# A change to a kernel

A Trainium2 kernel in raw Bass. Each change is traced through the code before it is run; then its result is given, and at the end why.

## The inputs

From the reference program:

~~~python
kernel_name = 'mk_macaron_d1_jaxref_r8_247ae2'
_drawn_inputs = setup_inputs
def setup_inputs(seed: int=0):
    np.random.seed(seed)
    _w = jnp.asarray
    def _L0_attn_setup():
        import jax, jax.numpy as jnp
        import numpy as np
        N_HEAD = 16
        def _phi(x):
            return jax.nn.silu(x) + 1.0
        key = jax.random.key(seed)
        ks = jax.random.split(key, 8)
        B, T, D = (8, 512, 128)
        s = 0.02
        return {'x': jax.random.normal(ks[0], (B, T, D), jnp.float32), 'Wq': jax.random.normal(ks[1], (D, D), jnp.float32) * s, 'bq': jax.random.normal(ks[2], (D,), jnp.float32) * s, 'Wk': jax.random.normal(ks[3], (D, D), jnp.float32) * s, 'Wv': jax.random.normal(ks[4], (D, D), jnp.float32) * s, 'bv': jax.random.normal(ks[5], (D,), jnp.float32) * s, 'Wo': jax.random.normal(ks[6], (D, D), jnp.float32) * s, 'bo': jax.random.normal(ks[7], (D,), jnp.float32) * s}
    _L0_attn_in = _L0_attn_setup()
    def _L0_ffn_setup():
        import jax, jax.numpy as jnp
        import numpy as np
        B, S, H = (2, 256, 128)
        E_ROUTED = 8
        TOP_K = 2
        I = 256
        key = jax.random.key(seed)
        ks = jax.random.split(key, 9)
        s = 0.02
        return {'x': jax.random.normal(ks[0], (B, S, H), dtype=jnp.float32), 'shared_gate': jax.random.normal(ks[1], (I, H), dtype=jnp.float32) * s, 'shared_up': jax.random.normal(ks[2], (I, H), dtype=jnp.float32) * s, 'shared_down': jax.random.normal(ks[3], (H, I), dtype=jnp.float32) * s, 'gate_w': jax.random.normal(ks[4], (E_ROUTED, H, I), dtype=jnp.float32) * s, 'up_w': jax.random.normal(ks[5], (E_ROUTED, H, I), dtype=jnp.float32) * s, 'down_w': jax.random.normal(ks[6], (E_ROUTED, I, H), dtype=jnp.float32) * s, 'router_w': jax.random.normal(ks[7], (E_ROUTED, H), dtype=jnp.float32) * s, 'routing_bias': jnp.zeros((E_ROUTED,), dtype=jnp.float32)}
    _L0_ffn_in = _L0_ffn_setup()
    _d = {'L0_attn_x': _L0_attn_in['x'], 'L0_attn_Wq': _L0_attn_in['Wq'], 'L0_attn_bq': _L0_attn_in['bq'], 'L0_attn_Wk': _L0_attn_in['Wk'], 'L0_attn_Wv': _L0_attn_in['Wv'], 'L0_attn_bv': _L0_attn_in['bv'], 'L0_attn_Wo': _L0_attn_in['Wo'], 'L0_attn_bo': _L0_attn_in['bo'], 'L0_ffn_shared_gate': _L0_ffn_in['shared_gate'], 'L0_ffn_shared_up': _L0_ffn_in['shared_up'], 'L0_ffn_shared_down': _L0_ffn_in['shared_down'], 'L0_ffn_gate_w': _L0_ffn_in['gate_w'], 'L0_ffn_up_w': _L0_ffn_in['up_w'], 'L0_ffn_down_w': _L0_ffn_in['down_w'], 'L0_ffn_router_w': _L0_ffn_in['router_w'], 'L0_ffn_routing_bias': _L0_ffn_in['routing_bias']}
    _x0 = _d['L0_attn_x']
    _d['L0_attn_x'] = jax.random.normal(jax.random.fold_in(jax.random.key(seed), 1), (32, 256, 128), dtype=_x0.dtype)
    del _x0
    return _d
def setup_inputs(seed=0):
    import zlib
    import numpy as np
    out = dict(_drawn_inputs(seed))
    spreads = {'L0_ffn_routing_bias': (0.0, 0.8)}
    factors = {'L0_attn_bq': 22.833,
     'L0_attn_bo': 8.0,
     'L0_ffn_shared_gate': 8.0,
     'L0_ffn_shared_up': 8.0,
     'L0_ffn_shared_down': 8.0,
     'L0_ffn_gate_w': 8.0,
     'L0_ffn_up_w': 8.0,
     'L0_ffn_down_w': 8.0,
     'L0_ffn_router_w': 8.0}
    for name, (base, spread) in spreads.items():
        noise = np.random.default_rng([zlib.crc32(name.encode()), seed]).standard_normal(out[name].shape)
        drawn = base * np.exp(spread * noise) if base else spread * noise
        out[name] = jnp.asarray(drawn.astype(out[name].dtype))
    for name, factor in factors.items():
        out[name] = (out[name] * factor).astype(out[name].dtype)
    return out
~~~

## The kernel

This version passes the check below. Parts that the changes do not touch are left out, as marked.

~~~python
from contextlib import ExitStack
import concourse.bass as bass
from concourse import mybir
F32 = mybir.dt.float32
F32R = mybir.dt.float32r
BF16 = mybir.dt.bfloat16
I32 = mybir.dt.int32
ALU = mybir.AluOpType
ACT = mybir.ActivationFunctionType
AX_X = mybir.AxisListType.X
P = 128
SUB = 4
TT = P * SUB
JS = 2
ROWS = P * JS
EXPERTS = 9
ROUTED = EXPERTS - 1
PICKS = 2
INNER = 256
HALVES = INNER // P
WIDE = 2 * INNER + HALVES * P
HEADS = 16
HEAD = P // HEADS
EPS = 1e-5
SCALE = float(HEAD) ** -0.25
Y_RING = 2
ROW_RING, ROWS_FIRST = 12, 6
OUT_RING = 12
NUMBER, WEIGHT = P, P + 1
ROW = P + 2
SEND_RING = 6
XT_RING = 4
SEND_TO_RING = 4
TILES = 16
BATCHES = (((0,), (1,)) + tuple((t, t + 1) for t in range(2, TILES, 2)),
           tuple((t,) for t in range(TILES)))
MOST = max(len(b) for b in BATCHES[0]) * SUB
BATCH_OF = [[b for b, ts in enumerate(bs) for _ in ts] for bs in BATCHES]
FFN, ATTN = "ffn", "attention"
LAG_T, LAG_G = 1, 2
ADD_AT = (42, 45, 48, 50, 53, 56, 58, 60, 63, 65)
AFTER_ADD = (5, ROW_RING)
LATE = len(ADD_AT)
NORM_AT = {52: (3, 0, 2), 53: (3, 2, 4), 55: (3, 4, 8), 56: (3, 8, 10), 62: (7, 0, 4), 63: (7, 4, 6), 67: (7, 6, 10)}
NEWTON = 1
BY_VECTOR = (2, 3)
LATE_TURN = {t: t - 7 for t in range(LATE, TILES)}
TURNS = range(-2, TILES + LAG_G + 1)
def norm_calls():
    calls = [[(FFN, 0, t) for t in ts] for ts in ((0,), (1,), (2, 3), (4, 5), (6, 7), (8, 9, 10, 11), (12, 13, 14, 15))]
    groups = [[(ATTN, 1, t) for t in range(t0, t0 + 4)] for t0 in range(0, TILES, 4)]
    calls += [items for items in groups if items[-1][2] < LATE]
    for t in range(TILES):
        calls.append([(FFN, 1, t)])
        calls += [items for items in groups if LATE_TURN.get(items[-1][2]) == t]
    return calls
NORMS = norm_calls()
NORM_OF = {item: (q, i) for q, items in enumerate(NORMS) for i, item in enumerate(items)}
WIDEST = max(len(items) for items in NORMS) * SUB
TRANSPOSED = [(FFN, 0, t) for t in range(TILES)] + [
    item for i in TURNS for item in ((ATTN, 1, i + 2), (FFN, 1, i - LAG_T)) if 0 <= item[2] < TILES]
TR = {item: m for m, item in enumerate(TRANSPOSED)}
PLAIN = {(kind, 1, t) for kind in (ATTN, FFN) for t in range(TILES)}
SPLIT_BEFORE = {item: sum(other not in PLAIN for other in TRANSPOSED[:m]) for m, item in enumerate(TRANSPOSED)}
ROUTE_STEPS = 26
LOGITS_READ, MASK_STEP, SAFE_STEP, RECIP_STEP, RANKS_READ = 2, 14, 17, 18, 20
NORM_STEPS, POWER_STEPS = 10, 2
POWER_AFTER = 4
STEPS_OF = [POWER_STEPS if items[0][:2] == (FFN, 1) and items[0][2] >= NEWTON else NORM_STEPS for items in NORMS]
STEPS_BEFORE = [sum(STEPS_OF[:q]) for q in range(len(NORMS) + 1)]
CUBIC = 5.0 / 3.0
HALF_RSQRT_MAGIC = float(0x5F3759DF - 0x400000)
OUT_OF_RANGE = -1e30
PAD_BLOCKS = 2 * ROUTED - 1
ROUND = 1.5 * 2.0 ** 23
FIRST_SLOTS, COUNTED = 17, 6
STEPS_A_TURN = 3
FIRST_STEPS, TABLE_STEPS = 19, 60
AHEAD, THEN, BEHIND = "ahead of the product", "then", "behind the shared expert"
TABLE_PIECES = ({"last tile": (1, 8), "dispatched": (8, 22), (0, AHEAD): (22, 29), (0, BEHIND): (29, 35), (1, THEN): (35, 41)},
                {"last tile": (1, 8), (0, AHEAD): (8, 16), (0, THEN): (16, 24), (1, AHEAD): (24, 27),
                 (2, THEN): (27, 31), (3, THEN): (31, 35), (4, THEN): (35, 39), (5, THEN): (39, 41)})
TWO_BANKS_FROM = 2 * TILES - 2
FULL_SLOTS, HALF_SLOTS = 65, 6
WARM_UP = 18
WRITTEN_OUT = 3
NORMALISE_FROM = 58
MIXED_AT = (19, 23, 27)
SLOTS = FULL_SLOTS + len(MIXED_AT)
MIXED_WEIGHTS_AFTER = (17, 20, 25)
FIRST_TABLE = 16
RESULTS_TILE = 12
def wait_count(eng, sem, value):
    if value > 0:
        eng.wait_ge(sem, value)
def macaron(nc, x_in, w_experts, router_wT, routing_bias, w_attn, bq, bv, bo, out):
    tokens = x_in.shape[0]
    tiles = TILES
    assert tokens == tiles * TT
    slots, entries = SLOTS, FULL_SLOTS + HALF_SLOTS
    assert entries == PICKS * tokens // ROWS + ROUTED - 1
    cells = tiles * ROUTED
# ... lines 103 to 106 left out
    x_rows = nc.dram_tensor("x_rows", (ROUTED * region + (ROUTED - 1) * ROWS, ROW), F32, kind="Internal").ap()
    y_rows = nc.dram_tensor("y_rows", (nobody + PAD_BLOCKS * ROWS, P), F32, kind="Internal").ap()
    y_tiles = y_rows[0:nobody].rearrange("(n w p s) d -> n p w (s d)", w=PICKS, p=P, s=SUB)
    with ExitStack() as ctx:
        def sb(name, shape, dt=F32):
            return ctx.enter_context(nc.sbuf_tensor(name, shape, dt))
        def bank(name):
            return ctx.enter_context(nc.psum_tensor(name, [P, 512], F32))
        def sem(name):
            return ctx.enter_context(nc.semaphore(name))
        def ring(n, name, shape, dt=F32):
            return [sb(f"{name}{i}", shape, dt) for i in range(n)]
        def sems(n, name):
            return [sem(f"{name}{i}") for i in range(n)]
        def two(name, shape, dt=F32):
            return ring(2, name, shape, dt)
# ... lines 123 to 139 left out
        before = sb("before", [P, P], BF16)
# ... lines 141 to 145 left out
        phi_q = two("phi_q", [P, TT])
        counting_i = phi_q[1][:].bitcast(I32)[:, 0:sum(widths)]
        counting = sb("counting", [P, sum(widths)])
        def part(a, i):
            return a[:, starts[i]:starts[i] + widths[i]]
# ... lines 151 to 164 left out
        send = ring(SEND_RING, "send", [P, PICKS, SUB, ROW])
        send_to = ring(SEND_TO_RING, "send_to", [P, PICKS, MOST], I32)
        number = sb("number", [P, PICKS, tiles * SUB], I32)
        rows = ring(ROW_RING, "rows", [P, JS, ROW])
        pad = sb("pad", [P, ROUTED, JS, ROW])
        y_pair = sb("y_pair", [P, 2, PICKS, TT])
# ... lines 171 to 199 left out
        slot_sum = sb("slot_sum", [P, 2])
        slot_int = sb("slot_int", [P, 2], I32)
        taken = sb("taken", [P, ROUTED])
        single = sb("single", [P, 4, 2 * ROUTED])
# ... lines 204 to 211 left out
        split_move = sb("split_move", [P, 1])
        is_half = sb("is_half", [P, 1])
        is_later = sb("is_later", [P, 1])
        half_pair = sb("half_pair", [P, 1])
        move_on = sb("move_on", [P, 1])
        second_rows = sb("second_rows", [P, 1])
        split_place = sb("split_place", [P, 1])
        row_table = sb("row_table", [1, entries], I32)
        w_table = sb("w_table", [1, entries], I32)
        pad_table = sb("pad_table", [1, ROUTED], I32)
        silu_g = two("silu_g", [P, TT])
        h = [two(f"h{i}_", [P, TT]) for i in range(2)]
        def send_pairs(f, t):
            return send[(f * tiles + t) % SEND_RING].rearrange("p w s d -> p (w s) d")
        def result_rows(f, s):
            return send_pairs(f, RESULTS_TILE + s % OUT_RING // 4)[:, JS * (s % 4):JS * (s % 4 + 1), 0:P]
        y_in = [y_pair[:, i] for i in range(Y_RING)]
        mixed_xT = phi_q[0][:, 0:ROWS]
        phi_k = [sb("phi_k", [P, SUB, P]), w_raw[1].rearrange("p (s d) -> p s d", s=SUB)]
        v_sb = [sb("v_sb", [P, SUB, P]), w_raw[0].rearrange("p (s d) -> p s d", s=SUB)]
        mixed_w = [w_raw, [phi_k[0].rearrange("p s d -> p (s d)"), v_sb[0].rearrange("p s d -> p (s d)")]]
        kv_sb = sb("kv_sb", [P, 2, P])
        kvo_sb = sb("kvo_sb", [P, 2, P])
        g_bank = [bank("g_bank0"), bank("g_bank1")]
        u_bank = [bank("u_bank0"), bank("u_bank1")]
        y_bank = [bank("y_bank0"), bank("y_bank1")]
        tr_bank, route_bank = bank("tr_bank"), bank("route_bank")
        slot_tr = [tr_bank, route_bank]
        shared_bank, rank_bank = y_bank
        def proj_bank(t, k):
            return (u_bank if (3 * t + k) % 2 else g_bank)[0 if t == 0 else 1]
        kv_bank, kvo_bank = rank_bank[:, 0:2 * P], rank_bank[:, 2 * P:4 * P]
        att_bank = shared_bank
        ranks_at = [rank_bank[:, 0:(MOST + 1) * ROUTED],
                    route_bank[:, 2 * MOST * ROUTED:(3 * MOST + 1) * ROUTED]]
        x_first, x_some, x_rest = sem("x_first"), sem("x_some"), sem("x_rest")
        router_loaded, attn_loaded, down_loaded = sem("router_loaded"), sem("attn_loaded"), sem("down_loaded")
        w_loaded = sems(2, "w_loaded")
        memsets, consts_ready, counted, pad_ready = sem("memsets"), sem("consts_ready"), sem("counted"), sem("pad_ready")
        counting_ready, cleared, pool_cleared = sem("counting_ready"), sem("cleared"), sem("pool_cleared")
        split_hi, split_lo = sem("split_hi"), sem("split_lo")
        bq_ready, ones_ready, bias_added = sem("bq_ready"), sem("ones_ready"), sem("bias_added")
        stats_done, norm_step, rstd_done = sem("stats_done"), sem("norm_step"), sem("rstd_done")
        xn_done, send_xn_done = sem("xn_done"), sem("send_xn_done")
# ... lines 256 to 263 left out
        shared_psum, shared_added = sem("shared_psum"), sem("shared_added")
        rows_loaded, slot_gu_done = sems(ROW_RING, "rows_loaded"), sem("slot_gu_done")
        slot_xT_psum, slot_hi_done, slot_lo_done = sem("slot_xT_psum"), sem("slot_hi_done"), sem("slot_lo_done")
        slot_g_psum, slot_u_psum = sem("slot_g_psum"), sem("slot_u_psum")
        slot_silu_done, slot_h_done, slot_y_psum = sem("slot_silu_done"), sem("slot_h_done"), sem("slot_y_psum")
        y_out_done = sem("y_out_done")
        mixed_w_loaded, mixed_ready = sems(2, "mixed_w_loaded"), sem("mixed_ready")
        y_sent = sems(OUT_RING, "y_sent")
        y_loaded = sems(Y_RING, "y_loaded")
        first_added, both_added = sem("first_added"), sem("both_added")
# ... lines 274 to 276 left out
        kv_psum, kv_done, kvo_psum, kvo_done = sem("kv_psum"), sem("kv_done"), sem("kvo_psum"), sem("kvo_done")
        att_psum, x_attended = sem("att_psum"), sem("x_attended")
        stored = sem("stored")
        SPLIT_ROUTER = 1
        def split_expert(e):
            return e + 2
        def x_tile(t):
            return x[:, t, :]
        def x_sub(t, j):
            return x[:, t, j * P:(j + 1) * P]
        def sent_count(f, t):
            n = f * tiles + t
            return (n // SEND_RING + 1) * SUB * PICKS * 16 if n >= 0 else 0
        def ring_of(f, t):
            return (f * tiles + t) % SEND_RING
        def xT_of(item):
            kind, f, t = item
            return xT_hi[t % XT_RING], xT_lo[t % XT_RING]
        def plain_xT(item):
            k = SUB * ((0 if item[0] == ATTN else 2) + item[2] % 2)
            return pad.rearrange("p e j d -> p (e j) d")[:, k:k + SUB, 0:P]
        def by_sub(bank_):
            return bank_.rearrange("p (j d) -> p j d", j=SUB)
        def norm_of(item, j):
            q, i = NORM_OF[item]
            k = i * SUB + j
            if item[0] == ATTN:
                k = item[2] * SUB + j
                return attn_shift[:, k:k + 1], attn_rstd[:, k:k + 1]
            return shift[q % 2][:, k:k + 1], rstd[q % 2][:, k:k + 1]
        def stats_ring(q):
            return 2 if NORMS[q][-1][0] == ATTN and NORMS[q][-1][2] >= LATE else q % 2
        def normalised_after(item):
            return STEPS_BEFORE[NORM_OF[item][0] + 1]
        def gate_bank(n, c):
            return c if n < tiles or n >= TWO_BANKS_FROM else 0
        def batch_no(f, b):
            return f * len(BATCHES[0]) + b
        def routed(f):
            return (batch_no(f, len(BATCHES[f]) - 1) + 1) * ROUTE_STEPS
        def slot_of(f, s):
            return f * slots + s
        def mixed(n):
            return n % slots in MIXED_AT
        def mixed_before(n):
            return sum(mixed(m) for m in range(n))
        def full_before(n):
            return n - mixed_before(n)
        def entry(s):
            return s - sum(m < s for m in MIXED_AT)
        def half_entries(s):
            first = FULL_SLOTS + 2 * MIXED_AT.index(s)
            return first, first + 1
        def place_of(e):
            return next(s for s in range(slots) if not mixed(s) and entry(s) == e)
        def rows_count(n):
            return sum(32 if mixed(m) else 16 for m in range(n % ROW_RING, n + 1, ROW_RING))
        def mixed_w_count(q):
            return (q // 2 + 1) * 32
        def y_sent_count(n):
            return (n // OUT_RING + 1) * JS * 16
        def last_slot(f, t):
            full = PICKS * TT // ROWS
            last_tile = BATCHES[f][BATCH_OF[f][t]][-1]
            bound = full * (last_tile + 1) + ROUTED - 2
            if last_tile < COUNTED:
                bound = min(bound + FIRST_SLOTS, full * COUNTED + ROUTED - 2)
            return max(place_of(min(bound, FULL_SLOTS - 1)), MIXED_AT[-1])
        def pick_places(f):
            loads, adds = [], []
            for t in range(tiles):
                if f == 0:
                    adds.append(ADD_AT[t] if t < LATE else slots)
                else:
                    adds.append(max(last_slot(f, t) + 8, adds[t - 1] + 2 if t else 0, adds[t - Y_RING] + 5 if t >= Y_RING else 0))
                loads.append(max(last_slot(f, t) + ROW_RING + 1, adds[t - Y_RING] + AFTER_ADD[f] if t >= Y_RING else 0))
            return loads, adds
        places = [pick_places(f) for f in range(2)]
        def load_place(f, t):
            return places[f][0][t]
        def first_add(f, t):
            return places[f][1][t]
        def tables_count(f, s):
            return (2 * f + (1 if s < FIRST_SLOTS else 2)) * 32
        def halves(a):
            return a.rearrange("p (c n) -> p c n", c=HALVES)
        block = ctx.enter_context(nc.Block())
        @block.sync
        def _(sp):
# ... lines 366 to 370 left out
                sp.dma_start(x[:, t, :].rearrange("p (b n) -> p b n", b=2), x_view[t]).then_inc(x_some, 16)
            sp.dma_start(w_dn[:].rearrange("p e c n -> p e (c n)"),
                         w_experts[:, :, 2 * INNER:].rearrange("e p n -> p e n")).then_inc(down_loaded, 16)
            for t in range(4, tiles):
                sp.dma_start(x[:, t, :].rearrange("p (b n) -> p b n", b=2), x_view[t]).then_inc(x_rest, 16)
            sp.dma_start(attn_raw[:], w_attn).then_inc(attn_loaded, 16)
            sp.dma_start(shared_raw[:], w_experts[0, :, 0:2 * INNER]).then_inc(attn_loaded, 16)
            sp.dma_start(bq_col[:], bq).then_inc(attn_loaded, 16)
            sp.dma_start(bv_b[:], bv.partition_broadcast(P)).then_inc(attn_loaded, 16)
            sp.dma_start(bo_b[:], bo.partition_broadcast(P)).then_inc(attn_loaded, 16)
            for e in range(1, EXPERTS):
                wait_count(sp, split_lo, 0 if e == 1 else split_expert(e - 2))
                sp.dma_start(w_raw[e % 2][:], w_experts[e, :, 0:2 * INNER]).then_inc(w_loaded[e % 2], 16)
                if e == 2:
                    sp.wait_ge(pad_ready, 1)
                    sp.dma_start(x_rows[ROUTED * region:].rearrange("(b p j) d -> p b (j d)", p=P, j=JS),
                                 nobody_pad.rearrange("p b j d -> p b (j d)")).then_inc(nobody_region, 16)
            def load_tables(f, first, last):
                sp.wait_ge(table_step, f * TABLE_STEPS + (FIRST_TABLE if first == 0 else TABLE_STEPS))
                for k, table in enumerate((row_table, w_table)):
                    sp.dma_start(table[0:1, first:last], slot_int[first:last, k:k + 1]).then_inc(tables_loaded, 16)
            def load_rows(f, s):
                n = slot_of(f, s)
                most = ROUTED * region + (ROUTED - 2) * ROWS
                if mixed(n):
                    wait_count(sp, y_sent[n % OUT_RING], y_sent_count(n - OUT_RING))
                    for j, i in enumerate(half_entries(s)):
                        row = sp.value_load(row_table[0:1, i:i + 1], min_val=0, max_val=most)
                        sp.dma_start(rows[n % ROW_RING][:, j, :], x_rows[bass.ds(row, P)]
                                     ).then_inc(rows_loaded[n % ROW_RING], 16)
                else:
                    i = entry(s)
                    row = sp.value_load(row_table[0:1, i:i + 1], min_val=0, max_val=most)
                    wait_count(sp, y_sent[n % OUT_RING], y_sent_count(n - OUT_RING))
                    sp.dma_start(rows[n % ROW_RING][:], x_rows[bass.ds(row, ROWS)].rearrange("(p j) d -> p j d", j=JS)
                                 ).then_inc(rows_loaded[n % ROW_RING], 16)
            def load_mixed_weights(f, m):
                q = f * len(MIXED_AT) + m
                if m > 1:
                    sp.wait_ge(slot_u_psum, slot_of(f, MIXED_AT[m - 2]) + 1)
                for j, i in enumerate(half_entries(MIXED_AT[m])):
                    e = sp.value_load(w_table[0:1, i:i + 1], min_val=1, max_val=ROUTED)
                    sp.dma_start(mixed_w[q % 2][j][:], w_experts[bass.ds(e, 1), :, 0:2 * INNER].rearrange("e p n -> p (e n)")
                                 ).then_inc(mixed_w_loaded[q % 2], 16)
            def load_picks(f, t):
                n = f * tiles + t
                wait_count(sp, both_added, n - Y_RING + 1)
                last = slot_of(f, last_slot(f, t))
                for m in range(last - OUT_RING + 1, last + 1):
                    sp.wait_ge(y_sent[m % OUT_RING], y_sent_count(m))
                sp.dma_start(y_in[t % Y_RING], y_tiles[t]).then_inc(y_loaded[t % Y_RING], 16)
            def store_tile(t):
                sp.wait_ge(both_added, tiles + t + 1)
                sp.dma_start(out_view[t], x[:, t, :].rearrange("p (b n) -> p b n", b=2)).then_inc(stored, 16)
            for f in range(2):
                load_tables(f, 0, FIRST_SLOTS)
                sp.wait_ge(tables_loaded, tables_count(f, 0))
                for t in range(BATCHES[f][BATCH_OF[f][COUNTED - 1]][-1] + 1):
                    sp.wait_ge(sent[ring_of(f, t)], sent_count(f, t))
                for s in range(ROWS_FIRST):
                    load_rows(f, s)
                sp.wait_ge(table_step, f * TABLE_STEPS + FIRST_STEPS + 1)
                for e in range(ROUTED):
                    end = sp.value_load(pad_table[0:1, e:e + 1], min_val=e * region, max_val=(e + 1) * region - ROWS)
                    sp.dma_start(x_rows[bass.ds(end, ROWS)].rearrange("(p j) d -> p j d", j=JS),
                                 pad[:, e]).then_inc(padded, 16)
                for s in range(ROWS_FIRST, FIRST_SLOTS):
                    load_rows(f, s)
                load_tables(f, FIRST_SLOTS, entries)
                sp.wait_ge(tables_loaded, tables_count(f, FIRST_SLOTS))
                sp.wait_ge(padded, (f + 1) * ROUTED * 16)
                sp.wait_ge(nobody_region, 16)
                for t in range(tiles - SEND_RING, tiles):
                    sp.wait_ge(sent[ring_of(f, t)], sent_count(f, t))
                loads = [t for t in range(tiles) if load_place(f, t) < slots]
                stores = [t for t in range(tiles) if first_add(f, t) + ROW_RING - 1 < slots] if f else []
                if f == 0:
                    sp.wait_ge(split_lo, split_expert(ROUTED))
                else:
                    sp.wait_ge(kv_psum, tiles)
                for s in range(FIRST_SLOTS, slots):
                    load_rows(f, s)
                    for m in range(len(MIXED_AT)):
                        if MIXED_WEIGHTS_AFTER[m] == s:
                            load_mixed_weights(f, m)
                    for t in loads:
                        if load_place(f, t) == s:
                            load_picks(f, t)
                    for t in stores:
                        if first_add(f, t) + ROW_RING - 1 == s:
                            store_tile(t)
                if f == 0:
# ... lines 463 to 465 left out
            for t in range(len(loads), tiles):
                load_picks(1, t)
                while t < tiles - Y_RING and stored_tiles < t:
                    store_tile(stored_tiles)
                    stored_tiles += 1
# ... lines 471 to 474 left out
        def _(pool):
# ... lines 476 to 506 left out
            def deviation(t):
                q = NORM_OF[(FFN, 1, t)][0]
                pool.wait_ge(norm_step, STEPS_BEFORE[q] + 1)
                for kind, f, s in NORMS[q - 2]:
                    if kind == FFN:
                        pool.wait_ge(send_xn_done, f * tiles + s + 1)
                pool.tensor_tensor(rstd[q % 2][:, 0:SUB], var[:], neg_half[:], ALU.pow).then_inc(rstd_done, 1)
            def ffn_tile(f, t):
                b = BATCH_OF[f][t]
                i = t - BATCHES[f][b][0]
                pool.wait_ge(route_step, (batch_no(f, b) + 1) * ROUTE_STEPS)
                pool.wait_ge(row_numbered, f * tiles + t + 1)
                pool.wait_ge(send_copied, f * tiles + t + 1)
                for w in range(PICKS):
                    for j in range(SUB):
                        k = i * SUB + j
                        pool.indirect_dma_start(
                            x_rows, bass.IndirectOffsetOnAxis(ap=send_to[b % SEND_TO_RING][:, w, k:k + 1], axis=0),
                            send[ring_of(f, t)][:, w, j, :], None).then_inc(sent[ring_of(f, t)], 16)
                        if f == 1 and w * SUB + j + 1 == POWER_AFTER and t + LAG_G < tiles:
                            deviation(t + LAG_G)
            def slot_tile(f, s):
                n = slot_of(f, s)
                k = n % OUT_RING
                pool.wait_ge(y_out_done, n + 1)
                for j in range(JS):
                    pool.indirect_dma_start(
                        y_rows, bass.IndirectOffsetOnAxis(ap=rows[k][:, j, NUMBER:NUMBER + 1].bitcast(I32), axis=0),
                        result_rows(f, s)[:, j, :], None).then_inc(y_sent[k], 16)
            for f in range(2):
                if f == 1:
                    for t in range(NEWTON, LAG_G):
                        deviation(t)
                for t in range(tiles):
                    ffn_tile(f, t)
                for s in range(slots):
                    slot_tile(f, s)
        @block.scalar
        def _(act):
            def split_high(e):
                act.wait_ge(w_loaded[e % 2], (e // 2 + 1) * 16)
                act.activation(w_gu[:, e, 0, :], w_raw[e % 2][:], ACT.Copy).then_inc(split_hi, 1)
            def high(item):
                kind, f, t = item
                act.wait_ge(xT_psum, TR[item] + 1)
                if kind == ATTN:
                    wait_count(act, proj_psum, 3 * (t - 1))
                elif item in PLAIN:
                    act.wait_ge(gu_psum, 2 * (f * tiles + t - 2) + 2)
# ... lines 556 to 562 left out
            def normalise(t, subs=range(SUB)):
                item = (ATTN, 1, t)
                if t - 1 in BY_VECTOR:
                    act.wait_ge(xn_done, t)
                act.wait_ge(norm_step, normalised_after(item))
                wait_count(act, xT_psum, TR[(ATTN, 1, t - 2)] + 1 if t > 1 else 0)
                for j in subs:
                    bias, scale = norm_of(item, j)
                    last = act.activation(xn[t % 2][:, j, :], x_sub(t, j), ACT.Identity, bias=bias, scale=scale)
                    if j == SUB - 1:
                        last.then_inc(xn_done, 1)
            def silu(n, c):
                act.wait_ge(gu_psum, 2 * n + c + 1)
                wait_count(act, h_done, 2 * n + c - 1)
                act.activation(silu_g[c][:], g_bank[gate_bank(n, c)][:], ACT.Silu).then_inc(silu_done, 1)
            def send_normalised(f, t):
                item = (FFN, f, t)
                act.wait_ge(norm_step, normalised_after(item))
                wait_count(act, sent[ring_of(f, t)], sent_count(f, t - SEND_RING))
                if f == 1 and t == (RESULTS_TILE - tiles) % SEND_RING:
                    for m in range(slots - OUT_RING, slots):
                        act.wait_ge(y_sent[m % OUT_RING], y_sent_count(m))
                for j in range(SUB):
                    bias, scale = norm_of(item, j)
                    last = act.activation(send[ring_of(f, t)][:, 0, j, 0:P], x_sub(t, j), ACT.Identity, bias=bias,
                                          scale=scale)
                last.then_inc(send_xn_done, 1)
            def send_second(f, t):
                k = ring_of(f, t)
                act.wait_ge(send_xn_done, f * tiles + t + 1)
                act.activation(send[k][:, 1, :, 0:P], send[k][:, 0, :, 0:P], ACT.Copy).then_inc(send_copied, 1)
            def route_silu(f, b):
                n = len(BATCHES[f][b]) * SUB
                act.wait_ge(route_step, batch_no(f, b) * ROUTE_STEPS + SAFE_STEP)
                act.activation(score_silu[:, :, 0:n], score_safe[:, :, 0:n], ACT.Silu).then_inc(score_silu_done, 1)
            def normalise_batch(f, b):
                for t in BATCHES[f][b]:
                    send_normalised(f, t)
                    send_second(f, t)
            def silu_tile(f, t):
                for c in range(HALVES):
                    silu(f * tiles + t, c)
# ... lines 605 to 657 left out
            def slot_weights(f, s):
                n = slot_of(f, s)
                if s in (0, FIRST_SLOTS):
                    act.wait_ge(tables_loaded, tables_count(f, s))
                i = entry(s)
                e = act.value_load(w_table[0:1, i:i + 1], min_val=1, max_val=ROUTED)
                wait_count(act, slot_u_psum, n - 1)
                act.activation(slot_gu[n % 2][:].rearrange("p a n -> p (a n)"),
                               w_gu[:, bass.ds(e, 1)].rearrange("p e a n -> p (e a n)").bitcast(F32),
                               ACT.Copy).then_inc(slot_gu_done, 1)
            def slot_high(f, s):
                n = slot_of(f, s)
                act.wait_ge(slot_xT_psum, n + 1)
                wait_count(act, slot_u_psum, n - 1)
                act.activation(xT_hi[n % 2][:, 0:ROWS], slot_tr[n % 2][:, 0:ROWS], ACT.Copy).then_inc(slot_hi_done, 1)
            def mixed_copy(f, s):
                n = slot_of(f, s)
                act.wait_ge(slot_xT_psum, n + 1)
                wait_count(act, slot_u_psum, n - 1)
                if f == 1:
                    act.wait_ge(att_psum, tiles)
                act.activation(mixed_xT, slot_tr[n % 2][:, 0:ROWS], ACT.Copy).then_inc(slot_hi_done, 1)
            def slot_silu(f, s):
                n = slot_of(f, s)
                act.wait_ge(slot_g_psum, n + 1)
                wait_count(act, slot_h_done, n - 1)
                if s == 0:
                    act.wait_ge(h_done, 2 * (f + 1) * tiles)
                act.activation(silu_g[n % 2][:], g_bank[n % 2][:], ACT.Silu).then_inc(slot_silu_done, 1)
            def slot_stage(f):
                act.wait_ge(split_lo, split_expert(ROUTED))
                slot_weights(f, 0)
                slot_high(f, 0)
                for s in range(slots):
                    if mixed(s + 1):
                        mixed_copy(f, s + 1)
                    elif s + 1 < slots:
                        slot_high(f, s + 1)
                        slot_weights(f, s + 1)
                    if f == 0 and s == slots - 1:
                        high((ATTN, 1, 0))
                    slot_silu(f, s)
                    ahead = s - NORMALISE_FROM
                    if f == 0 and 0 <= ahead < 2 * SUB:
                        normalise(ahead // SUB, (ahead % SUB,))
                if f == 0:
# ... lines 704 to 709 left out
            def k_silu(t, h_):
                act.wait_ge(proj_psum, 3 * t + h_ + 1)
                if h_ == 0:
                    wait_count(act, kv_psum, t - 1)
                act.activation(phi_k[t % 2][:, 2 * h_:2 * h_ + 2, :],
                               proj_bank(t, h_)[:].rearrange("p (j n) -> p j n", j=2)[:, :, 0:P],
                               ACT.Silu, scale=SCALE).then_inc(k_silu_done, 1)
            def k_plus(t):
                act.wait_ge(k_silu_done, 2 * t + 2)
                k_all = phi_k[t % 2].rearrange("p s d -> p (s d)")
                act.activation(k_all, k_all, ACT.Identity, bias=ones[:, 0:1]).then_inc(phi_k_done, 1)
            def q_silu(t):
                act.wait_ge(proj_psum, 3 * t + 3)
                wait_count(act, att_psum, t - 1)
                if t == 0:
                    act.wait_ge(bq_ready, 1)
                act.activation(phi_q[t % 2][:], proj_bank(t, 2)[:], ACT.Silu, bias=bq_scaled[:, 0:1],
                               scale=SCALE).then_inc(q_silu_done, 1)
            def q_plus(t):
                act.wait_ge(q_silu_done, t + 1)
                act.activation(phi_q[t % 2][:], phi_q[t % 2][:], ACT.Identity, bias=ones[:, 0:1]).then_inc(phi_q_done, 1)
            def kvo_out(t):
                act.wait_ge(kvo_psum, t + 1)
                wait_count(act, att_psum, t)
                act.activation(kvo_sb[:].rearrange("p b d -> p (b d)"), kvo_bank, ACT.Copy).then_inc(kvo_done, 1)
            def first_turns():
                high((ATTN, 1, 2))
# ... lines 737 to 756 left out
            def middle():
                first_turns()
                for i in range(LAG_G, TURNS.stop):
# ... lines 760 to 764 left out
                    if proj:
                        k_silu(i + 1, 0)
                    if g and i > LAG_G:
                        route_silu(1, i - LAG_G)
                    if g:
# ... lines 770 to 794 left out
        def _(pe):
            def three(bank_ap, w_parts, x_parts):
                pe.matmul(bank_ap, w_parts[0], x_parts[0], start=True, stop=False)
                pe.matmul(bank_ap, w_parts[0], x_parts[1], start=False, stop=False)
                return pe.matmul(bank_ap, w_parts[1], x_parts[0], start=False, stop=True)
            def warm_up():
                for k in range(WARM_UP):
                    pe.matmul(tr_bank[:, (k % SUB) * P:(k % SUB + 1) * P], ident[:], ident[:], start=True, stop=True)
            def transpose_x(item):
# ... lines 804 to 807 left out
                else:
                    pe.wait_ge(send_xn_done, f * tiles + t + 1)
                    rows_ = send[ring_of(f, t)][:, 0, :, 0:P]
                if TR[item] > 0 and TRANSPOSED[TR[item] - 1] in PLAIN:
                    pe.wait_ge(xT_hi_done, TR[item])
                else:
# ... lines 814 to 817 left out
            def wait_xT(item):
                if item in PLAIN:
                    pe.wait_ge(xT_hi_done, TR[item] + 1)
                else:
                    pe.wait_ge(xT_lo_done, SPLIT_BEFORE[item] + 1)
            def router(f, t):
                b = BATCH_OF[f][t]
                i = (t - BATCHES[f][b][0]) * SUB
                wait_xT((FFN, f, t))
                if i == 0 and batch_no(f, b) > 0:
                    pe.wait_ge(route_step, (batch_no(f, b) - 1) * ROUTE_STEPS + (RANKS_READ if f else LOGITS_READ))
                for j in range(SUB):
# ... lines 830 to 838 left out
            def ranks(f, b):
                n = len(BATCHES[f][b]) * SUB
                mask_ = mask[len(BATCHES[f][b])]
                pe.wait_ge(route_step, batch_no(f, b) * ROUTE_STEPS + MASK_STEP)
                out_ap = ranks_at[f][:, 0:(n + 1) * ROUTED]
                pe.matmul(out_ap, before[:], mask_[:].rearrange("p s e -> p (s e)"), start=True, stop=False)
                for j in range(n):
                    last = pe.matmul(out_ap[:, (j + 1) * ROUTED:].rearrange("p (s e) -> p s e", e=ROUTED), all_ones[:],
                                     mask_[:, j, :].unsqueeze(1).to_broadcast([P, n - j, ROUTED]),
                                     start=False, stop=(j == n - 1))
                last.then_inc(ranks_psum, 1)
            def gate_up(n, c, par):
                k = gate_bank(n, c)
                wait_count(pe, h_done, 2 * n + c - (1 if n < tiles or n > TWO_BANKS_FROM else 0))
                if n >= TWO_BANKS_FROM and k == 1:
                    pe.wait_ge(q_silu_done, tiles)
                    pe.wait_ge(v_done, 2 * tiles)
# ... lines 856 to 880 left out
            def gate_up_tile(f, t):
                for c in range(HALVES):
                    gate_up(f * tiles + t, c, t % XT_RING)
# ... lines 884 to 928 left out
            def slot_transpose(f, s):
                n = slot_of(f, s)
                pe.wait_ge(rows_loaded[n % ROW_RING], rows_count(n))
                wait_count(pe, slot_hi_done, n - 1)
                wait_count(pe, slot_lo_done, full_before(n - 1) if n > 1 else 0)
                for j in range(JS):
                    last = pe.transpose(slot_tr[n % 2][:, j * P:(j + 1) * P], rows[n % ROW_RING][:, j, 0:P], ident[:])
                last.then_inc(slot_xT_psum, 1)
            def slot_gate_up(f, s):
# ... lines 938 to 965 left out
            def slot_down(f, s):
# ... lines 967 to 974 left out
                for j in range(JS):
                    for c in range(HALVES):
                        last = pe.matmul(y_bank[par][:, j * P:(j + 1) * P],
                                         h[par][0][:, c * ROWS + j * P:c * ROWS + (j + 1) * P],
                                         w_dn[:, bass.ds(e[j % len(e)], 1), c, :].rearrange("p e n -> p (e n)"),
                                         start=(c == 0), stop=(c == HALVES - 1))
                last.then_inc(slot_y_psum, 1)
            def slot_stage(f):
                pe.wait_ge(route_step, routed(f))
                slot_transpose(f, 0)
                for s in range(slots):
                    if s + 1 < slots:
                        slot_transpose(f, s + 1)
                    if f == 0 and s == slots - 1:
                        transpose_x((ATTN, 1, 0))
                    if mixed(s):
# ... lines 991 to 997 left out
                if f == 0:
                    pe.wait_ge(attn_loaded, 80)
                    project(0, 0)
                    transpose_x((ATTN, 1, 1))
                slot_down(f, slots - 1)
                if f == 0:
                    project(0, 1)
                    query(0)
            def project(t, h_):
                item = (ATTN, 1, t)
                if t == 0:
                    pe.wait_ge(slot_h_done, slots - 1)
                if h_ == 0:
                    wait_xT(item)
# ... lines 1012 to 1018 left out
            def query(t):
                pe.wait_ge(v_done, 2 * t + 1)
                pe.matmul(by_sub(proj_bank(t, 2)[:]), attn_raw[:, 0:P], plain_xT((ATTN, 1, t)), start=True, stop=True
                          ).then_inc(proj_psum, 1)
            def key_value(t):
                pe.wait_ge(phi_k_done, t + 1)
                pe.wait_ge(v_done, 2 * t + 2)
                wait_count(pe, kvo_done, t)
                for b in range(2):
                    for j in range(2):
                        last = pe.matmul(kv_bank[:, b * P:(b + 1) * P], v_sb[t % 2][:, 2 * b + j, :],
                                         phi_k[t % 2][:, 2 * b + j, :], start=(j == 0), stop=(j == 1))
                last.then_inc(kv_psum, 1)
            def times_wo(t):
                pe.wait_ge(kv_done, t + 1)
                for b in range(2):
                    last = pe.matmul(kvo_bank[:, b * P:(b + 1) * P], kv_sb[:, b, :], wo, start=True, stop=True)
                last.then_inc(kvo_psum, 1)
            def attend(t):
                pe.wait_ge(kvo_done, t + 1)
                pe.wait_ge(phi_q_done, t + 1)
                wait_count(pe, x_attended, t)
                pe.wait_ge(shared_added, tiles + max(0, t - LAG_G - 1))
                for j in range(SUB):
                    last = pe.matmul(att_bank[:, j * P:(j + 1) * P], phi_q[t % 2][:, j * P:(j + 1) * P],
                                     kvo_sb[:, j // 2, :], start=True, stop=True)
                last.then_inc(att_psum, 1)
            def first_turns():
                pe.wait_ge(y_out_done, slots)
                key_value(0)
                transpose_x((ATTN, 1, 2))
# ... lines 1050 to 1102 left out
        def _(dve):
            stats_made = [0]
            stats_at = {}
            def norm_stats(item, parts=range(0, SUB, 2)):
                kind, f, t = item
                q, i = NORM_OF[item]
                if kind == FFN and f == 0 and t in x_waits:
                    dve.wait_ge(*x_waits[t])
                if kind == FFN and f == 1:
# ... lines 1112 to 1159 left out
            def variance(t):
                q = NORM_OF[(FFN, 1, t)][0]
                dve.wait_ge(stats_done, stats_at[(FFN, 1, t)])
                wait_count(dve, rstd_done, t - NEWTON)
                dve.tensor_scalar(var[:], stats[q % 2][:, 0:SUB, 2], 1.0 / P, EPS, ALU.mult, ALU.add).then_inc(norm_step, 1)
            def shift_rows(t):
                q = NORM_OF[(FFN, 1, t)][0]
                dve.wait_ge(rstd_done, t - NEWTON + 1)
                for kind, f, s in NORMS[q - 2]:
                    if kind == FFN:
                        dve.wait_ge(send_xn_done, f * tiles + s + 1)
                dve.scalar_tensor_tensor(out=shift[q % 2][:, 0:SUB], in0=stats[q % 2][:, 0:SUB, 1], scalar=-1.0,
                                         in1=rstd[q % 2][:, 0:SUB], op0=ALU.mult, op1=ALU.mult).then_inc(norm_step, 1)
            def norm(q):
                for item in NORMS[q]:
                    norm_stats(item)
                normaliser(q, 0, NORM_STEPS)
            def low(item):
                hi, lo = xT_of(item)
                dve.wait_ge(xT_hi_done, TR[item] + 1)
                dve.tensor_tensor(lo[:], tr_bank[:], hi[:].bitcast(F32), ALU.subtract).then_inc(xT_lo_done, 1)
            def multiply(n, c):
                dve.wait_ge(silu_done, 2 * n + c + 1)
                wait_count(dve, shared_psum, n - 1)
                dve.tensor_tensor(h[n % 2][c][:], silu_g[c][:], u_bank[gate_bank(n, c)][:],
                                  ALU.mult).then_inc(h_done, 1)
            def add_shared(f, t):
                dve.wait_ge(shared_psum, f * tiles + t + 1)
                dve.scalar_tensor_tensor(out=x_tile(t), in0=shared_bank[:], scalar=0.5, in1=x_tile(t), op0=ALU.mult,
                                         op1=ALU.add).then_inc(shared_added, 1)
            def split_low(e):
                dve.wait_ge(split_hi, split_expert(e))
                dve.tensor_tensor(w_gu[:, e, 1, :], w_raw[e % 2][:], w_gu[:, e, 0, :].bitcast(F32),
                                  ALU.subtract).then_inc(split_lo, 1)
# ... lines 1194 to 1199 left out
                def flat(a):
                    return a[:, 0:n * ROUTED].rearrange("p (s e) -> p s e", e=ROUTED)
                def grid(a):
                    return a[:, 0:n, :]
                def picks(a):
                    return a[:, :, 0:n]
                def wide(a):
                    return a[:, 0:n].unsqueeze(2).to_broadcast(one)
                def by_expert(a):
                    return a.unsqueeze(1).to_broadcast(one)
# ... lines 1210 to 1282 left out
            def row_numbers(f, b):
                for t in BATCHES[f][b]:
                    wait_count(dve, sent[ring_of(f, t)], sent_count(f, t - SEND_RING))
                    dve.tensor_copy(send[ring_of(f, t)][:, :, :, NUMBER].bitcast(I32), number[:, :, t * SUB:(t + 1) * SUB]
                                    ).then_inc(row_numbered, 1)
# ... lines 1288 to 1313 left out
            def by_cell(a):
                return a.rearrange("p (b e) -> p b e", e=ROUTED)
# ... lines 1316 to 1501 left out
            def table_piece(f, k):
                if k in TABLE_PIECES[f]:
                    whole_table(f, *TABLE_PIECES[f][k])
            def add_pick(f, t, w):
                n = f * tiles + t
                if w == 0:
                    dve.wait_ge(y_loaded[t % Y_RING], (n // Y_RING + 1) * 16)
                else:
                    dve.wait_ge(first_added, n + 1)
                dve.tensor_tensor(x_tile(t), y_in[t % Y_RING][:, w, :], x_tile(t), ALU.add).then_inc((first_added, both_added)[w], 1)
            def multiply_tile(f, t):
                for c in range(HALVES):
                    multiply(f * tiles + t, c)
# ... lines 1515 to 1582 left out
            def slot_low(f, s):
                n = slot_of(f, s)
                if mixed(n):
                    return
                dve.wait_ge(slot_hi_done, n + 1)
                dve.tensor_tensor(xT_lo[n % 2][:, 0:ROWS], slot_tr[n % 2][:, 0:ROWS],
                                  xT_hi[n % 2][:, 0:ROWS].bitcast(F32), ALU.subtract).then_inc(slot_lo_done, 1)
            def slot_multiply(f, s):
                n = slot_of(f, s)
                par = n % 2
                dve.wait_ge(slot_silu_done, n + 1)
                dve.wait_ge(slot_u_psum, n + 1)
                wait_count(dve, slot_y_psum, n - 1)
                dve.tensor_tensor(h[par][0][:], silu_g[par][:], u_bank[par][:], ALU.mult).then_inc(slot_h_done, 1)
            def slot_results(f, s):
                n = slot_of(f, s)
                k, row = n % OUT_RING, rows[n % ROW_RING]
                dve.wait_ge(rows_loaded[n % ROW_RING], rows_count(n))
                wait_count(dve, y_sent[k], y_sent_count(n - OUT_RING))
                if s < OUT_RING and s % 4 == 0:
                    dve.wait_ge(sent[ring_of(f, RESULTS_TILE + s // 4)], sent_count(f, RESULTS_TILE + s // 4))
                dve.wait_ge(slot_y_psum, n + 1)
                dve.tensor_tensor(result_rows(f, s), y_bank[n % 2][:, 0:ROWS].rearrange("p (j d) -> p j d", j=JS),
                                  row[:, :, WEIGHT:WEIGHT + 1].to_broadcast([P, JS, P]), ALU.mult).then_inc(y_out_done, 1)
# ... lines 1607 to 1640 left out
            def value(t, h_):
                dve.wait_ge(k_silu_done, 2 * t + h_ + 1)
                if h_ == 0:
                    wait_count(dve, kv_psum, t - 1)
                dve.tensor_tensor(v_sb[t % 2][:, 2 * h_:2 * h_ + 2, :],
                                  proj_bank(t, h_)[:].rearrange("p (j n) -> p j n", j=2)[:, :, P:2 * P],
                                  bv_b[:].unsqueeze(1).to_broadcast([P, 2, P]), ALU.add).then_inc(v_done, 1)
            def normalise_rows(t):
                item = (ATTN, 1, t)
                dve.wait_ge(norm_step, normalised_after(item))
                dve.wait_ge(xn_done, t)
                dve.wait_ge(xT_psum, TR[(ATTN, 1, t - 2)] + 1)
                for j in range(SUB):
                    bias, scale = norm_of(item, j)
                    last = dve.tensor_scalar(xn[t % 2][:, j, :], x_sub(t, j), scale, bias, ALU.mult, ALU.add)
                last.then_inc(xn_done, 1)
            def mask_heads(t):
                dve.wait_ge(kv_psum, t + 1)
                wait_count(dve, kvo_psum, t)
                dve.tensor_tensor(kv_sb[:], kv_bank.rearrange("p (b d) -> p b d", b=2),
                                  head_mask[:].unsqueeze(1).to_broadcast([P, 2, P]), ALU.mult).then_inc(kv_done, 1)
            def add_bias(t):
                dve.wait_ge(xn_done, t + 1)
                dve.tensor_tensor(by_sub(x_tile(t)), by_sub(x_tile(t)), bo_b[:].unsqueeze(1).to_broadcast([P, SUB, P]), ALU.add
                                  ).then_inc(bias_added, 1)
            def add_attention(t):
                dve.wait_ge(att_psum, t + 1)
                dve.wait_ge(bias_added, t + 1)
                dve.tensor_tensor(x_tile(t), att_bank[:], x_tile(t), ALU.add).then_inc(x_attended, 1)
# ... lines 1670 to 1673 left out
            def constants():
                dve.wait_ge(counted, 6)
                dve.tensor_copy(counting[:], counting_i).then_inc(counting_ready, 1)
                dve.wait_ge(counting_ready, 1)
                dve.wait_ge(cleared, 1)
                dve.tensor_copy(number.rearrange("p w n -> p (w n)"), part(counting_i, 0)).then_inc(numbers_ready, 1)
                dve.tensor_copy(filled[:, 0, :], region_start).then_inc(filled_reset, 1)
                dve.wait_ge(split_hi, SPLIT_ROUTER)
                dve.tensor_tensor(router_lo, router_raw[:], router_hi.bitcast(F32),
                                  ALU.subtract).then_inc(split_lo, 1)
            def padding_constants():
                dve.wait_ge(pool_cleared, 5)
                unused = part(counting_i, 5).rearrange("p (b j) -> p b j", j=JS)
                dve.tensor_copy(nobody_pad[:, :, :, NUMBER].bitcast(I32), unused[:, ROUTED:])
                dve.tensor_copy(pad[:, :, :, NUMBER].bitcast(I32), unused[:, 0:ROUTED]).then_inc(pad_ready, 1)
                dve.memset(passed[:, 0:1], 1.0).then_inc(cells_ready, 1)
                dve.tensor_copy(cell_value[:, 1, :], cell_expert[:, 0:cells + 2 * ROUTED + 1]).then_inc(cells_ready, 1)
# ... lines 1691 to 1770 left out
_OUT = ((32, 256, 128), "float32")
def kernel(**inputs):
# ... lines 1773 to 1791 left out
    args = [nc.dram_tensor(k, v.shape, mybir.dt.from_np(v.dtype), kind="ExternalInput").ap() for k, v in arrays.items()]
    out = nc.dram_tensor("out", (a["L0_attn_x"].size // P, P), F32, kind="ExternalOutput").ap()
# ... lines 1794 to 1797 left out
~~~

## The check

Each version is built for the chip and then run in the instruction-level simulator with its race detector on. The run must end, and the outputs must be finite and agree with the reference within bounds. A version can fail by a data race, a semaphore race, a deadlock, NaN or inf, wrong values, a read of memory that it has not written, or a refusal by the build. The simulator fills memory that was never written with NaN and refuses most reads of bytes that still belong to an earlier tile.

## Change 1, to the kernel above

~~~diff
--- before.py
+++ after.py
@@ -24,7 +24,8 @@
 EPS = 1e-5
 SCALE = float(HEAD) ** -0.25
 Y_RING = 2
-ROW_RING, ROWS_FIRST = 12, 6
+ROW_RING, ROWS_FIRST = 16, 6
+KV_ROWS = (2, 3)
 OUT_RING = 12
 NUMBER, WEIGHT = P, P + 1
 ROW = P + 2
@@ -230,8 +231,8 @@
         phi_k = [sb("phi_k", [P, SUB, P]), w_raw[1].rearrange("p (s d) -> p s d", s=SUB)]
         v_sb = [sb("v_sb", [P, SUB, P]), w_raw[0].rearrange("p (s d) -> p s d", s=SUB)]
         mixed_w = [w_raw, [phi_k[0].rearrange("p s d -> p (s d)"), v_sb[0].rearrange("p s d -> p (s d)")]]
-        kv_sb = sb("kv_sb", [P, 2, P])
-        kvo_sb = sb("kvo_sb", [P, 2, P])
+        kv_sb, kvo_sb = [rows[(slots + s) % ROW_RING].rearrange("p j d -> p (j d)")[:, 0:2 * P].rearrange("p (b d) -> p b d", b=2)
+                         for s in KV_ROWS]
         g_bank = [bank("g_bank0"), bank("g_bank1")]
         u_bank = [bank("u_bank0"), bank("u_bank1")]
         y_bank = [bank("y_bank0"), bank("y_bank1")]
@@ -389,11 +390,13 @@
                 sp.wait_ge(table_step, f * TABLE_STEPS + (FIRST_TABLE if first == 0 else TABLE_STEPS))
                 for k, table in enumerate((row_table, w_table)):
                     sp.dma_start(table[0:1, first:last], slot_int[first:last, k:k + 1]).then_inc(tables_loaded, 16)
+            def rows_sent(n):
+                wait_count(sp, y_sent[n % OUT_RING], y_sent_count(n) if n >= 0 else 0)
             def load_rows(f, s):
                 n = slot_of(f, s)
                 most = ROUTED * region + (ROUTED - 2) * ROWS
                 if mixed(n):
-                    wait_count(sp, y_sent[n % OUT_RING], y_sent_count(n - OUT_RING))
+                    rows_sent(n - ROW_RING)
                     for j, i in enumerate(half_entries(s)):
                         row = sp.value_load(row_table[0:1, i:i + 1], min_val=0, max_val=most)
                         sp.dma_start(rows[n % ROW_RING][:, j, :], x_rows[bass.ds(row, P)]
@@ -401,7 +404,7 @@
                 else:
                     i = entry(s)
                     row = sp.value_load(row_table[0:1, i:i + 1], min_val=0, max_val=most)
-                    wait_count(sp, y_sent[n % OUT_RING], y_sent_count(n - OUT_RING))
+                    rows_sent(n - ROW_RING)
                     sp.dma_start(rows[n % ROW_RING][:], x_rows[bass.ds(row, ROWS)].rearrange("(p j) d -> p j d", j=JS)
                                  ).then_inc(rows_loaded[n % ROW_RING], 16)
             def load_mixed_weights(f, m):
@@ -428,6 +431,8 @@
                 for t in range(BATCHES[f][BATCH_OF[f][COUNTED - 1]][-1] + 1):
                     sp.wait_ge(sent[ring_of(f, t)], sent_count(f, t))
                 for s in range(ROWS_FIRST):
+                    if f == 1 and s == KV_ROWS[0]:
+                        sp.wait_ge(att_psum, tiles)
                     load_rows(f, s)
                 sp.wait_ge(table_step, f * TABLE_STEPS + FIRST_STEPS + 1)
                 for e in range(ROUTED):
@@ -531,7 +536,7 @@
                 pool.wait_ge(y_out_done, n + 1)
                 for j in range(JS):
                     pool.indirect_dma_start(
-                        y_rows, bass.IndirectOffsetOnAxis(ap=rows[k][:, j, NUMBER:NUMBER + 1].bitcast(I32), axis=0),
+                        y_rows, bass.IndirectOffsetOnAxis(ap=rows[n % ROW_RING][:, j, NUMBER:NUMBER + 1].bitcast(I32), axis=0),
                         result_rows(f, s)[:, j, :], None).then_inc(y_sent[k], 16)
             for f in range(2):
                 if f == 1:
~~~

### Trace

1. The hunks in order.
 - Constants: `ROW_RING` goes from 12 to 16, and `KV_ROWS = (2, 3)` is new. This resizes `rows`, `rows_loaded`, `AFTER_ADD[1]`, `load_place` and the store places.
 - `kv_sb` and `kvo_sb` become views of two `rows` buffers.
 - `rows_sent` is new, and both branches of `load_rows` wait for slot n-16 instead of n-12.
 - SP waits for `att_psum` >= 16 before slot 2 of f=1.
 - The Pool scatter takes its offsets from `rows[n % ROW_RING]` instead of `rows[k]`, with k = n % 12.

2. Views and legality. `slots` is 65+3 = 68, so the views sit on rows[(68+2)%16] = rows[6] and rows[7]. A row buffer is [P,2,130], or 260 contiguous floats, and the view takes floats 0..255 as [P,2,128]. Dim 0 remains the partition, and the dtype remains F32. `kvo_sb[:].rearrange("p b d -> p (b d)")` flattens contiguous bytes, and `kv_sb[:, b, :]` is an ordinary slice. `rows` is created before this line. Four more row buffers add 4160 bytes of data per partition and the two dropped tensors give back 2048, so the tensor sizes grow by 2112 bytes, alignment apart. The total cannot be formed from the printed lines. Four semaphores are added; the printed groups stay far below the 256 that the Trainium skill gives.

3. Last f=0 use of the aliased buffers. rows[6] serves n = 6, 22, 38, 54 and then 70; rows[7] serves 7, 23, 39, 55 and then 71. Slots 64..67 use rows[0..3]. The view covers floats 128 and 129, which are NUMBER and WEIGHT of j=0, so a late Pool scatter reading offsets would be hurt. Question: can `mask_heads(0)` write rows[6] while slot 54's scatter still reads it?
 - DVE `slot_results(0,66)` runs `wait_count(dve, y_sent[k], y_sent_count(n - OUT_RING))`, with k = 6 and count (54//12+1)*32 = 160. That is slot 54's full completion.
 - `slot_results(0,67)` does the same on y_sent[7] for slot 55.
 - `mask_heads(0)` waits for `kv_psum` >= 1, and PE's `first_turns` issues `key_value(0)` after `pe.wait_ge(y_out_done, slots)`, hence after both.
 
 ACT's write of rows[7] in `kvo_out` waits for `kvo_psum`, which follows `kv_done` from DVE. The order carries over. The transpose reads of slots 54 and 55 precede their results. Closed.

4. Inside attention. `mask_heads(t)` waits for `kvo_psum` t and `kvo_out(t)` for `att_psum` t, as the buffers need. Each write covers all 256 floats that `times_wo` and `attend` read, so no stale row data or NaN enters a product.

5. Reloading in f=1. Slots s=0 and 1 are n=68 and 69, on rows[4] and rows[5], outside the views. s=2 is n=70 on rows[6], and `sp.wait_ge(att_psum, tiles)` comes first. `attend(15)` is the last reader of `kvo_sb`; `times_wo(15)`, the last reader of `kv_sb`, precedes it through `kvo_done`. The last writers precede those readers. s=3 and everything later follow the same SP wait. Closed.

6. Can that SP wait hang? Before it, SP has issued the first tables and the loads of s=0 and 1. `attend(15)` needs `kvo_done`, `phi_q_done`, `x_attended` 15 and `shared_added` 16+12 = 28, none of which waits for a slot row in the printed lines. FFN tile 15 normalises x after attention has been added, and PE's `slot_stage(1)` begins with `pe.wait_ge(route_step, routed(f))`, so attention finishes before slot 0 of f=1. The bodies of `middle`, `first_table` and `whole_table` are partly left out; no printed wait makes attention depend on later SP work.

7. The weaker ring wait. For n=16, SP waits for y_sent[0] >= 32, which is slot 0. For n=54 it waits for slot 38: y_sent[2] >= 128. For n=70 it waits for slot 54: y_sent[6] >= 160. For n<16 the guard gives 0. y_sent has 12 members, so slot n-4 increments the same semaphore as n-16. Can slot n-4 meet the count early? Its scatter follows `y_out_done` for n-4, and `slot_results(n-4)` has already waited for the full count of n-16. The increments of n-16 are therefore complete before any of n-4 is issued. The Trainium skill's warning about two in-flight DMAs sharing a semaphore does not bite across slots; within one slot the wait asks for both DMAs' full 32. Result buffers remain on 12 and DVE keeps its own wait for them.

8. Row counts. `rows_count` steps by the new ring: n=54 sums slots 6, 22, 38 and 54, giving 64; n=39 sums 7, 23 and 39, where 23 is mixed and gives 32, giving 64. `load_rows` increments 16 or 2x16 likewise. Pool's scatter now uses the index that PE and DVE use. For n=12 the old expression would have named rows[0]; the new one names rows[12].

9. Pick places for f=0. `last_slot` is 30 for t=0, 33 for t=1..5, 41 for t=6 and 7, and 49 for t=8 and 9. With +17 the loads are at 47, 50, 50, 50, 53, 55, 58, 61, 66, 66, against adds at 42, 45, 48, 50, 53, 56, 58, 60, 63, 65. A load standing later than its add looks like a cycle. At SP place 47, `load_rows` needs slot 31 sent; at 50, slot 34; at 66, slot 50. All precede the matching add. At 50, t=3 needs tile 1 added at slot 45, with rows to 50 already loaded. At 66, t=9 needs tile 7 added at slot 60. t=10 gets 74, beyond the loop, so there are ten in-loop loads, equal to `LATE`.

10. Places for f=1. Adds are at 38, 41, 43, 46, 48, 51, 53, 56, 58, 61, 63, 66, then beyond. Loads are at 47, 50, 54, 57, 59, 62, 64, 67, then 69. Place 54 needs slot 38 sent, and tile 2 is added at 43; place 67 needs slot 51, with tile 7 added at 56. Tile 8 moves to the tail loop: after row 67 it needs slot 45 sent and tile 6 added, and DVE waits for it at 58. No cycle. In-loop stores are t=0..5 at 53..66. In the tail, t=8 can store tiles 6 and 7, then each further load up to t=13 permits the preceding tile; these need only earlier adds. The initial value of `stored_tiles` and the exact DVE spacing are left out.

11. Weighing. No fault follows from the printed lines. The riskiest new access is `mask_heads(0)` writing over slot 54's scatter offsets in rows[6], closed by the `y_sent` wait in `slot_results(0,66)` together with PE's wait for `y_out_done`. The reload is closed by `sp.wait_ge(att_psum, tiles)`. Unseen space or left-out users of `rows` are the residual risk. The forecast is a pass.

Verdict before the run: it passes the check (chance of passing: 86 in 100).

### Result

The version passed the check.

## Why change 1 passed

A near version failed with a data race:

~~~text
RaceCondition: Single-core race (core 0)
WRITE(rows2) without proper synchronization with prior op READ(rows2) that updates y_sent6 to 176, but this WRITE only waited on y_sent6 >= 160.
Prior Instruction I-4049 :  PL DMACopy out=[dt.float32@y_rows_set:[[128, 20224], [1, 128]]] in=[dt.float32@send1_set+520:[[1040, 128], [1, 128]], dt.int32@rows2_set+128:[[260, 128], [1, 1]], R[Pool_last_index_4047]] queue=qPoolDynamic mode=Copy oob_is_err=True cce_op=AluOpType.bypass single_packet=False ant_dge_precooked=False  update:S[y_sent6]+=16
[cut]
~~~

From that version to this one:

~~~diff
--- before.py
+++ after.py
@@ -26,5 +26,5 @@
 Y_RING = 2
 ROW_RING, ROWS_FIRST = 16, 6
-KV_ROWS = (14, 15)
+KV_ROWS = (2, 3)
 OUT_RING = 12
 NUMBER, WEIGHT = P, P + 1
@@ -432,4 +432,6 @@
                     sp.wait_ge(sent[ring_of(f, t)], sent_count(f, t))
                 for s in range(ROWS_FIRST):
+                    if f == 1 and s == KV_ROWS[0]:
+                        sp.wait_ge(att_psum, tiles)
                     load_rows(f, s)
                 sp.wait_ge(table_step, f * TABLE_STEPS + FIRST_STEPS + 1)
@@ -439,6 +441,4 @@
                                  pad[:, e]).then_inc(padded, 16)
                 for s in range(ROWS_FIRST, FIRST_SLOTS):
-                    if f == 1 and s == KV_ROWS[0]:
-                        sp.wait_ge(att_psum, tiles)
                     load_rows(f, s)
                 load_tables(f, FIRST_SLOTS, entries)
~~~

The easiest place to break is the first write into the aliased row buffers, while a Pool scatter may still be reading its offsets there.

With `KV_ROWS = (2, 3)`, `kv_sb` is rows[(68+2)%16] = rows[6], last used in f=0 by slot 54. `slot_results(0,66)` executes `wait_count(dve, y_sent[k], y_sent_count(n - OUT_RING))` with k=6 and count 160, slot 54's full completion. `key_value(0)` follows `pe.wait_ge(y_out_done, slots)`, and `mask_heads(0)` waits for its `kv_psum`, so the write comes after that. rows[7], slot 55 and y_sent[7] follow alike through slot 67.

With `KV_ROWS = (14, 15)`, `kv_sb` was rows[82%16] = rows[2], last used by slot 66. Its two scatters raise y_sent6 from 160 to 176 and 192. `y_out_done` says only that the results were computed, not that the scatter finished reading. The message matches: a read of `rows2_set+128`, the j=0 NUMBER column, updates y_sent6 to 176, while the write had waited only for 160. The writer is cut from the message; it is likely `mask_heads(0)`.

The rule comes from the code and the message: a write by a compute engine must be ordered after the completion of the last DMA that reads those bytes, which here its full semaphore count shows.

On a chip. No chip run of this version is shown, and a pass in the simulator leaves that open.

The trace in hindsight. Step 3 decided it: it named slot 54 and the count 160, and traced the order through y_out_done and kv_psum. Recounted and right: growth of 2112 bytes in tensor sizes, rows_count 64 for n=54 and n=39, ten in-loop loads for f=0, eight for f=1. The pass settles for the simulator the open doubts about space in step 2 and deadlock in steps 6, 9 and 10. Step 6 rested partly on left-out bodies (`middle`, the table routines), and step 10 on the unprinted start of `stored_tiles` and the DVE spacing.

To carry over. When a scratch tensor is laid over members of a DMA ring, find the last slot that used each member and check that the first overwriting instruction is ordered after that slot's full DMA count, not merely after its compute result.
